# A change to a kernel

A Trainium2 kernel in Tile for eight cores. Each change is traced through the code before it is run; then its result is given, and at the end why.

## The inputs

From the reference program:

~~~python
kernel_name = 'mk_macaron_d1_jaxref_r8_874bb7'
~~~

The reference program's inputs, by name, type and shape, before any split over the cores:

~~~text
L0_attn_x: bfloat16 [4, 512, 128]
L0_attn_attn_W: bfloat16 [128, 256]
L0_attn_attn_b: bfloat16 [256]
L0_attn_freq_W: bfloat16 [256, 64]
L0_attn_freq_b: bfloat16 [64]
L0_attn_out_W: bfloat16 [128, 128]
L0_attn_out_b: bfloat16 [128]
L0_attn_proj_W: bfloat16 [128, 128]
L0_attn_proj_b: bfloat16 [128]
L0_attn_identity: bfloat16 [128]
L0_ffn_norm_weight: bfloat16 [128]
L0_ffn_router_w: bfloat16 [8, 128]
L0_ffn_router_b: bfloat16 [8]
L0_ffn_fc1_w: bfloat16 [8, 512, 128]
L0_ffn_fc1_b: bfloat16 [8, 512]
L0_ffn_fc2_w: bfloat16 [8, 128, 512]
L0_ffn_fc2_b: bfloat16 [8, 128]
~~~

## The kernel

This version passes the check below.

~~~python
import contextlib
import math
import concourse.bass as bass
from concourse import mybir
F32 = mybir.dt.float32
BF = mybir.dt.bfloat16
F16 = mybir.dt.float16
I32 = mybir.dt.int32
I16 = mybir.dt.int16
ALU = mybir.AluOpType
ACT = mybir.ActivationFunctionType
AX = mybir.AxisListType
ALL = [list(range(8))]
PASSES = 5
NJ = 16
NT1 = 17.0
TURN = 65536.0
SCALE = TURN / (2.0 * math.pi)
MAGIC = 12582912.0
def input_shard_spec():
    e8 = ("core_a", "core_b", "hbm")
    return {
        "L0_attn_x": (("core_a", "core_b"), None, None),
        "L0_ffn_fc1_w": (e8, None, None),
        "L0_ffn_fc1_b": (e8, None),
        "L0_ffn_fc2_w": (e8, None, None),
        "L0_ffn_fc2_b": (e8, None),
    }
def kernel(tc, ins, outs):
    nc = tc.nc
    x = ins["L0_attn_x"]
    V, S, G_, P = nc.vector, nc.scalar, nc.gpsimd, nc.tensor
    ET = mybir.EngineType
    LNEXP = "natural_log_exp_and_others"
    msched = contextlib.ExitStack()
    msched.enter_context(tc.manual_schedule(engines={ET.DVE, ET.PE, ET.Activation}))
    S.preload_act_table_set(LNEXP)
    with tc.sbuf_pool(name="sb", bufs=1) as sb:
        def T(name, shape, dt=F32):
            return sb.tile(shape, dt, name=name)
        def bcast(dst, src, pattern, stream, kind="repeat"):
            with tc.collective(replica_groups=ALL, shared_outs=[dst], sems=1, stream=stream) as cc:
                (recv,) = cc.sems
                inc = cc.remote_dma_broadcast_einops(dst, src, remote_sem=recv, **{kind: pattern})
                cc.wait_inc(recv, inc, acquire=[dst])
        def col(ap):
            return ap.rearrange("(p o) -> p o", o=1)
        ones = T("ones", [128, 128], BF)
        V.memset(ones[:], 1.0)
        vpid = V.partition_id()
        par = V.snap(vpid % 2)
        xa = T("xa", [128, 4, 128], BF)
        nc.sync.dma_start(out=xa[:], in_=x[0].rearrange("(p r) c -> p r c", r=4))
        wr8 = T("wr8", [8, 128], BF)
        S.dma_start(out=wr8[:], in_=ins["L0_ffn_router_w"][:, :])
        nw8 = T("nw8", [8, 128], BF)
        nc.sync.dma_start(out=nw8[:], in_=ins["L0_ffn_norm_weight"][:].partition_broadcast(8))
        nw = T("nw", [128, 1], BF)
        nc.sync.dma_start(out=nw[:], in_=col(ins["L0_ffn_norm_weight"][:]))
        f1w = T("f1w", [128, 4, 128], BF)
        S.dma_start(out=f1w[:], in_=ins["L0_ffn_fc1_w"][0].rearrange("(p k) h -> p k h", k=4))
        rb = T("rb", [128, 8], BF)
        nc.sync.dma_start(out=rb[:], in_=ins["L0_ffn_router_b"][:].partition_broadcast(128))
        f2w = T("f2w", [128, 512], BF)
        S.dma_start(out=f2w[:], in_=ins["L0_ffn_fc2_w"][0])
        aw = T("aw", [128, 256], BF)
        nc.sync.dma_start(out=aw[:], in_=ins["L0_attn_attn_W"][:, :])
        ow = T("ow", [128, 128], BF)
        nc.sync.dma_start(out=ow[:], in_=ins["L0_attn_out_W"][:, :])
        wf = T("wf", [128, 2, 64], BF)
        nc.sync.dma_start(out=wf[:], in_=ins["L0_attn_freq_W"][:, :].rearrange("(t c) f -> c t f", t=2))
        f1b = T("f1b", [128, 4], BF)
        nc.sync.dma_start(out=f1b[:], in_=ins["L0_ffn_fc1_b"][0].rearrange("(p k) -> p k", k=4))
        bq = T("bq", [128, 1], BF)
        nc.sync.dma_start(out=bq[:], in_=col(ins["L0_attn_attn_b"][0:128]))
        obc = T("obc", [128, 1], BF)
        nc.sync.dma_start(out=obc[:], in_=col(ins["L0_attn_out_b"][:]))
        idc = T("idc", [128, 1], BF)
        nc.sync.dma_start(out=idc[:], in_=col(ins["L0_attn_identity"][:]))
        fbr = T("fbr", [128, 64], BF)
        nc.sync.dma_start(out=fbr[:], in_=ins["L0_attn_freq_b"][:].partition_broadcast(128))
        f2b = T("f2b", [128, 128], BF)
        nc.sync.dma_start(out=f2b[:], in_=ins["L0_ffn_fc2_b"][0].partition_broadcast(128))
        bv = T("bv", [128, 128], BF)
        nc.sync.dma_start(out=bv[:], in_=ins["L0_attn_attn_b"][128:256].partition_broadcast(128))
        obr = T("obr", [128, 128], BF)
        nc.sync.dma_start(out=obr[:], in_=ins["L0_attn_out_b"][:].partition_broadcast(128))
        pw = T("pw", [128, 128], BF)
        nc.sync.dma_start(out=pw[:], in_=ins["L0_attn_proj_W"][:, :])
        pbr = T("pbr", [128, 128], BF)
        nc.sync.dma_start(out=pbr[:], in_=ins["L0_attn_proj_b"][:].partition_broadcast(128))
        idb = T("idb", [128, 128], BF)
        G_.memset(idb[:], 0.0)
        G_.affine_select(out=idb[:], in_=idb[:], compare_op=ALU.not_equal, fill=1.0,
                         base=0, pattern=[[-1, 128]], channel_multiplier=1)
        id8 = T("id8", [8, 8])
        cen = T("cen", [128, 128], BF)
        nwf = T("nwf", [128, 1])
        f1bf = T("f1bf", [128, 4])
        eps10 = T("eps10", [128, 1])
        eps5 = T("eps5", [128, 1])
        on1 = ones[:]
        row1 = ones[0:1, :]
        wn8 = T("wn8", [8, 128])
        wsum = T("wsum", [8, 2])
        wc8 = T("wc8", [8, 128])
        class Banks:
            def __init__(self, name):
                self.pool = tc.psum_pool(name=name, bufs=1, reuse_waits="tile")
                self.ps = self.pool.__enter__()
            def r(self):
                return self.ps.tile([128, 512], F32, name="r", bufs=2)
            def tr(self, n=128):
                return self.r()[:, 0:n // 2].bitcast(BF)
            def one(self, name):
                return self.ps.tile([128, 512], F32, name=name)
            def close(self):
                self.pool.__exit__(None, None, None)
        B = Banks("psm")
        wrT = T("wrT", [128, 8])
        x0b = T("x0b", [128, 2, 128], BF)
        def stats(tag, xin, mul, eps):
            st = T("st" + tag, [128, 2, 6])
            mv = T("mv" + tag, [128, 2, 2])
            bs = T("bs" + tag, [128, 2])
            rs = T("rs" + tag, [128, 2])
            for t in range(2):
                V.bn_stats(out=st[:, t, :], in_=xin[t])
            for t in range(2):
                V.bn_aggr(out=mv[:, t, :], in_=st[:, t, :])
            S.activation(out=bs[:], in_=mv[:, :, 1], func=ACT.Ln, scale=mul, bias=eps[:, 0:1])
            S.activation(out=rs[:], in_=bs[:], func=ACT.Exp, scale=-0.5)
            return mv, rs
        def front(tag, xin, mv, rs, xt, lbank, tbank, early):
            pk = T("pk" + tag, [128, 16])
            src = lbank[:, 0:16].rearrange("p (t e) -> p t e", t=2)
            xn = T("xn" + tag, [128, 2, 128], BF)
            xall = [T("xall%d" % t + tag, [128, 8, 128], BF) for t in range(2)]
            xTb = [T("xTb%d" % t + tag, [128, 128], BF) for t in range(2)]
            pxn = [None, None]
            def norm(t):
                V.tensor_scalar(out=xn[:, t, :], in0=xin[t], scalar1=mv[:, t, 0:1],
                                scalar2=rs[:, t:t + 1], op0=ALU.subtract, op1=ALU.mult)
            def turn(t):
                pxn[t] = tbank(t)
                return P.transpose(pxn[t], xn[:, t, :], idb[:])
            def send(t):
                V.tensor_copy(xTb[t][:], pxn[t])
                bcast(xall[t][:], xTb[t][:], "R p f -> S p R f", "x%d" % t)
            def logits():
                for t in range(2):
                    l = P.matmul(src[:, t, :], lhsT=xt[t], rhs=wrT[:], start=True, stop=True)
                return l
            lg = T("lg" + tag, [128, 2, 8])
            nmx = T("nmx" + tag, [128, 2])
            ex = T("ex" + tag, [128, 2, 8])
            sm = T("sm" + tag, [128, 2])
            rsm = T("rsm" + tag, [128, 2])
            p = T("p" + tag, [128, 8, 2])
            if early:
                norm(0)
                turn(0)
                norm(1)
                turn(1)
                S.activation(out=e18[:], in_=q18[:], func=ACT.Exp)
                V.tensor_copy(wrT[:], pr)
                V.tensor_copy(nwf[:], nw[:])
                send(0)
                send(1)
                f1trans()
                lastp = logits()
                f2p = f2trans()
                V.tensor_scalar(out=cen[:], in0=idb[:], scalar1=-1.0 / 128, scalar2=None, op0=ALU.add)
            else:
                logits()
            for t in range(2):
                V.scalar_tensor_tensor(out=lg[:, t, :], in0=src[:, t, :], scalar=rs[:, t:t + 1], in1=rb[:],
                                       op0=ALU.mult, op1=ALU.add)
            V.tensor_reduce(out=nmx[:], in_=lg[:], axis=AX.X, op=ALU.max, negate=True)
            if early:
                V.tensor_copy(f2T[:].rearrange("p k f -> p (k f)"), f2p)
            else:
                norm(0)
                norm(1)
                turn(0)
                lastp = turn(1)
            for t in range(2):
                laste = S.activation(out=ex[:, t, :], in_=lg[:, t, :], func=ACT.Exp, bias=nmx[:, t:t + 1])
            V.tensor_reduce(out=sm[:], in_=ex[:], axis=AX.X, op=ALU.add)
            if not early:
                send(0)
            V.reciprocal(out=rsm[:], in_=sm[:])
            lastv = V.tensor_tensor(out=p[:].rearrange("p e t -> p t e"), in0=ex[:],
                                    in1=rsm[:].unsqueeze(2).to_broadcast([128, 2, 8]), op=ALU.mult)
            bcast(pk[:].rearrange("p (r t) -> p r t", t=2), p[:], "R p S t -> S p R t", "z", "rearrange")
            if not early:
                send(1)
            return p, pk, xall, ex, (lastv, laste, lastp)
        x0s = [x0b[:, t, :] for t in range(2)]
        xtA = T("xtA", [128, 256])
        f1T = T("f1T", [128, 4, 128], BF)
        f2T = T("f2T", [128, 4, 128], BF)
        w3 = T("w3", [128, 384], BF)
        wqm = T("wqm", [128, 256], BF)
        wqf, wmf, wvc = wqm[:, 0:128], wqm[:, 128:256], w3[:, 256:384]
        bqf = T("bqf", [128, 128])
        bru = T("bru", [128, 128], BF)
        idr = T("idr", [128, 128], BF)
        win = T("win", [128, 256], BF)
        wf2 = wf[:].rearrange("c t f -> c (t f)")
        i18 = T("i18", [128, 18])
        jp1 = i18[:, 1:17]
        q18 = T("q18", [128, 18])
        r18 = T("r18", [128, 18])
        e18 = T("e18", [128, 18])
        d17 = T("d17", [128, 17])
        dw = T("dw", [128, 16])
        def search(tag, pk, fill):
            bank = B.one("pc")
            pc = bank[:, 0:64]
            thr, lo, w, base = e18[:, 1:17], None, None, None
            for it in range(PASSES):
                def tl(name, n=1):
                    return T("%s%d" % (name, it) + tag, [128, n])
                mk = T("mk%d" % (it % 2) + tag, [128, 16, NJ], BF)
                V.tensor_tensor(out=mk[:], in0=pk[:].unsqueeze(2).to_broadcast([128, 16, NJ]),
                                in1=thr.unsqueeze(1).to_broadcast([128, 16, NJ]), op=ALU.is_ge)
                warm((18, 8, 4, 4, 4)[it], bank[:, 128:256])
                for g in range(4):
                    P.matmul(pc, lhsT=on1, rhs=mk[:, 4 * g:4 * g + 4, :], start=(g == 0), stop=(g == 3))
                if 0 < it < PASSES - 1:
                    wq, base = tl("wq"), tl("base", NJ)
                    V.tensor_scalar(out=wq[:], in0=w[:], scalar1=1.0 / NT1, scalar2=None, op0=ALU.mult)
                    V.scalar_tensor_tensor(out=base[:], in0=jp1, scalar=wq[:, 0:1], in1=lo[:].to_broadcast([128, NJ]),
                                           op0=ALU.mult, op1=ALU.add)
                fill(it)
                cn = tl("cn", NJ)
                V.tensor_reduce(out=cn[:], in_=pc.rearrange("p (i j) -> p j i", i=4), axis=AX.X, op=ALU.add)
                jk, nlo = tl("jk", NJ), tl("lo")
                if it == 0:
                    jk2, nw = tl("jk2", NJ), tl("w")
                    V.scalar_tensor_tensor(out=jk[:], in0=cn[:], scalar=256.0, in1=dw[:],
                                           op0=ALU.is_ge, op1=ALU.mult, accum_out=nw[:])
                    V.scalar_tensor_tensor(out=jk2[:], in0=cn[:], scalar=256.0, in1=d17[:, 0:16],
                                           op0=ALU.is_ge, op1=ALU.mult, accum_out=nlo[:])
                    nthr = tl("thr", NJ)
                    V.scalar_tensor_tensor(out=nthr[:], in0=jp1, scalar=nw[:, 0:1], in1=nlo[:].to_broadcast([128, NJ]),
                                           op0=ALU.mult, op1=ALU.add)
                    w = nw
                else:
                    n = tl("n")
                    V.tensor_scalar(out=jk[:], in0=cn[:], scalar1=256.0, scalar2=None, op0=ALU.is_ge,
                                    op1=ALU.add, accum_out=n[:])
                    if it < PASSES - 1:
                        nthr = tl("thr", NJ)
                        V.scalar_tensor_tensor(out=nthr[:], in0=w[:].to_broadcast([128, NJ]), scalar=n[:, 0:1],
                                               in1=base[:], op0=ALU.mult, op1=ALU.add)
                    V.scalar_tensor_tensor(out=nlo[:], in0=n[:], scalar=w[:, 0:1], in1=lo[:],
                                           op0=ALU.mult, op1=ALU.add)
                    if it < PASSES - 1:
                        w = wq
                lo, thr = nlo, nthr[:]
                yield
            gk = T("gk" + tag, [128, 16], BF)
            V.scalar_tensor_tensor(out=gk[:], in0=pk[:], scalar=lo[:, 0:1], in1=pk[:], op0=ALU.is_ge, op1=ALU.mult)
            gr = T("gr" + tag, [128, 8, 2], BF)
            bcast(gr[:], gk[:].rearrange("p (r t) -> p r t", t=2), "R p S t -> S p R t", "g", "rearrange")
            gkf = T("gkf" + tag, [128, 16])
            V.tensor_copy(gkf[:], gk[:])
            yield gkf, gr
        def ffn(tag, xall, pk, fill):
            hTs = [T("hT%d" % t + tag, [128, 4, 1024], BF) for t in range(2)]
            pys = {}
            def fc1(n):
                t, k = n // 4, n % 4
                ph = B.ps.tile([128, 1024], F32, name="ph", bufs=2)
                for hf in range(2):
                    P.matmul(ph[:, hf * 512:(hf + 1) * 512], lhsT=f1T[:, k, :],
                             rhs=xall[t][:, hf * 4:(hf + 1) * 4, :], start=True, stop=True)
                return S.activation(out=hTs[t][:, k, :], in_=ph[:], func=ACT.Gelu, bias=f1bf[:, k:k + 1])
            def fc2(t, ks):
                gs = (1, 0)
                if ks[0] == 0:
                    if t == 1:
                        ph = B.ps.tile([128, 1024], F32, name="ph", bufs=2)
                    for g in gs:
                        b = B.r()[:] if t == 0 else ph[:, g * 512:(g + 1) * 512]
                        pys[t, g] = b.rearrange("p (r f) -> p r f", r=4)
                        P.matmul(pys[t, g], lhsT=row1, rhs=f2b[0:1].unsqueeze(1).to_broadcast([1, 4, 128]),
                                 start=True, stop=False)
                for k in ks:
                    for g in gs:
                        for i in range(4):
                            r = 4 * g + i
                            P.matmul(pys[t, g][:, i, :], lhsT=hTs[t][:, k, r * 128:(r + 1) * 128], rhs=f2T[:, k, :],
                                     start=False, stop=(k == 3 and i == 3))
            yes = [T("ye%d" % t + tag, [128, 8, 128], BF) for t in range(2)]
            yr = [T("yr%d" % t + tag, [128, 8, 128], BF) for t in range(2)]
            def gated(t, g, eng):
                gv = gkf[:].rearrange("p (r t) -> p r t", t=2)[:, 4 * g:4 * g + 4, t]
                if eng is V:
                    V.tensor_tensor(out=yes[t][:, 4 * g:4 * g + 4, :], in0=pys[t, g],
                                    in1=gv.unsqueeze(2).to_broadcast([128, 4, 128]), op=ALU.mult)
                else:
                    for i in range(4):
                        S.activation(out=yes[t][:, 4 * g + i, :], in_=pys[t, g][:, i, :], func=ACT.Copy,
                                     scale=gv[:, i:i + 1])
            def send(t):
                bcast(yr[t][:], yes[t][:], "R p S f -> S p R f", "y%d" % t, "rearrange")
            sr = search(tag, pk, fill)
            fc1(0)
            fc1(1)
            next(sr)
            fc1(2)
            next(sr)
            fc1(3)
            fc2(0, (0,))
            fc1(4)
            next(sr)
            fc2(0, (1,))
            fc1(5)
            fc2(0, (2,))
            next(sr)
            fc1(6)
            fc2(0, (3,))
            last = fc1(7)
            next(sr)
            fc2(1, (0, 1, 2))
            gkf, gr = next(sr)
            fc2(1, (3,))
            gated(0, 1, V)
            gated(0, 0, V)
            send(0)
            gsum = T("gsum" + tag, [128, 2])
            g2 = T("g2" + tag, [128, 2])
            rg = T("rg" + tag, [128, 2])
            V.tensor_reduce(out=gsum[:], in_=gr[:].rearrange("p e t -> p t e"), axis=AX.X, op=ALU.add)
            V.tensor_scalar(out=g2[:], in0=gsum[:], scalar1=1e-9, scalar2=2.0, op0=ALU.max, op1=ALU.mult)
            V.reciprocal(out=rg[:], in_=g2[:])
            gated(1, 1, S)
            gated(1, 0, V)
            send(1)
            fill(PASSES)
            warm(24, B.one("pw"))
            return yr, rg
        def combine(t, yr, po):
            for e in range(8):
                P.matmul(po, lhsT=idb[:], rhs=yr[t][:, e, :], start=(e == 0), stop=(e == 7))
        def residual(out, po, rg, t, xin):
            V.scalar_tensor_tensor(out=out, in0=po, scalar=rg[:, t:t + 1], in1=xin, op0=ALU.mult, op1=ALU.add)
        def warm(n, bank):
            for _ in range(n):
                P.matmul(bank[:, 0:128], lhsT=on1, rhs=on1, start=True, stop=True)
        wb = B.ps.tile([128, 1024], F32, name="ph", bufs=2)
        warm(21, wb)
        V.memset(eps10[:], 1e-10)
        V.memset(eps5[:], 1e-5)
        G_.iota(i18[:], pattern=[[1, 18]], base=0, channel_multiplier=0, allow_small_or_imprecise_dtypes=True)
        G_.tensor_scalar(out=q18[:], in0=i18[:], scalar1=-1.0, scalar2=16.0, op0=ALU.mult, op1=ALU.add)
        G_.tensor_scalar(out=r18[:], in0=q18[:], scalar1=10.0, scalar2=0.0, op0=ALU.subtract, op1=ALU.max)
        G_.tensor_tensor(out=r18[:], in0=r18[:], in1=r18[:], op=ALU.mult)
        G_.tensor_scalar(out=r18[:], in0=r18[:], scalar1=-3.1, scalar2=None, op0=ALU.mult)
        G_.tensor_scalar(out=q18[:], in0=q18[:], scalar1=-0.5, scalar2=None, op0=ALU.mult)
        G_.tensor_tensor(out=q18[:], in0=q18[:], in1=r18[:], op=ALU.add)
        V.tensor_copy(x0b[:], xa[:].rearrange("p (k r) c -> p k r c", r=2)[:, :, bass.ds(par, 1), :]
                      .rearrange("p k o c -> p k (o c)"))
        pxt = B.tr(256)
        for t in range(2):
            P.transpose(pxt[:, t * 128:(t + 1) * 128], x0s[t], idb[:])
        warm(13, wb)
        S.copy(xtA[:], pxt)
        V.tensor_copy(id8[:], idb[0:8, 0:8])
        mvA, rsA = stats("fA", x0s, 1.0 + 1e-5, eps10)
        V.scalar_tensor_tensor(out=wn8[:], in0=wr8[:], scalar=1.0, in1=nw8[:], op0=ALU.mult, op1=ALU.mult,
                               accum_out=wsum[:, 0:1])
        V.tensor_scalar(out=wsum[:, 1:2], in0=wsum[:, 0:1], scalar1=1.0 / 128, scalar2=None, op0=ALU.mult)
        V.tensor_scalar(out=wc8[:], in0=wn8[:], scalar1=wsum[:, 1:2], scalar2=None, op0=ALU.subtract)
        pr = B.one("pc")[:, 0:8]
        P.transpose(pr, wc8[:], id8[:])
        def f1trans():
            pt = B.one("pc")[:, 0:256].bitcast(BF)
            for k in range(4):
                P.transpose(pt[:, k * 128:(k + 1) * 128], f1w[:, k, :], idb[:])
            S.activation(out=f1T[:].rearrange("p k f -> p (k f)"), in_=pt, func=ACT.Copy, scale=nwf[:, 0:1])
        def f2trans():
            pt = B.tr(512)
            for k in range(4):
                P.transpose(pt[:, k * 128:(k + 1) * 128], f2w[:].rearrange("p (f k) -> p f k", k=4)[:, :, k], idb[:])
            return pt
        pA, pkA, xallA, exA, _ = front("A", x0s, mvA, rsA, [xtA[:, 0:128], xtA[:, 128:256]], B.one("pw"),
                                       lambda t: B.tr(), True)
        pair = vpid // 2
        src01 = [V.snap(9 - 9 * par + 2 * pair), V.snap(7 * par + 2 * pair + 1)]
        gdum = T("gdum", [128, 1])
        S.activation(out=gdum[:], in_=exA[:, 1, 0:1], func=ACT.Gelu)
        V.tensor_tensor(out=d17[:], in0=e18[:, 1:18], in1=e18[:, 0:17], op=ALU.subtract)
        V.tensor_copy(f1bf[:], f1b[:])
        V.tensor_tensor(out=dw[:], in0=d17[:, 1:17], in1=d17[:, 0:16], op=ALU.subtract)
        p3 = B.r()
        P.matmul(p3[:, 0:128], lhsT=aw[:, 0:128], rhs=cen[:], start=True, stop=True)
        P.matmul(p3[:, 128:256], lhsT=ow[:], rhs=idb[:], start=True, stop=True)
        P.matmul(p3[:, 256:384], lhsT=cen[:], rhs=aw[:, 128:256], start=True, stop=True)
        V.tensor_scalar(out=dw[:], in0=dw[:], scalar1=1.001 / NT1, scalar2=None, op0=ALU.mult)
        warm(10, wb)
        tot = T("tot", [128, 128])
        hib = T("hib", [128, 128], BF)
        e4 = T("e4", [128, 2])
        shm = T("shm", [128, 128], BF)
        xid = T("xid", [128, 130], BF)
        win0 = T("win0", [128, 128], BF)
        pbs = []
        def fill(it):
            pb = pbs[0] if pbs else None
            if it == 0:
                pb = B.one("pw")
                pbs.append(pb)
                P.matmul(pb[:, 0:128], lhsT=bq[:].to_broadcast([128, 128]), rhs=wf2, start=True, stop=True)
                P.matmul(pb[:, 128:256], lhsT=obc[:].to_broadcast([128, 128]), rhs=wf2, start=True, stop=True)
                P.matmul(pb[:, 256:320], lhsT=idc[:].to_broadcast([128, 128]), rhs=wf[:, 0, :], start=True, stop=True)
                V.tensor_copy(w3[:], p3[:, 0:384])
            elif it == 1:
                V.memset(idr[:], 0.0)
                V.tensor_scalar(out=bqf[:], in0=pb[:, 0:128], scalar1=SCALE, scalar2=None, op0=ALU.mult)
                V.tensor_scalar(out=tot[:, 0:64], in0=fbr[:], scalar1=SCALE, scalar2=None, op0=ALU.mult)
            elif it == 2:
                V.tensor_scalar(out=bru[:], in0=pb[:, 128:256], scalar1=SCALE, scalar2=None, op0=ALU.mult)
                V.tensor_scalar(out=tot[:, 64:128], in0=fbr[:], scalar1=SCALE, scalar2=TURN / 4, op0=ALU.mult, op1=ALU.add)
            elif it == 3:
                V.tensor_scalar(out=idr[0:1].rearrange("p (h f) -> p h f", h=2),
                                in0=pb[0:1, 256:320].unsqueeze(1).to_broadcast([1, 2, 64]), scalar1=SCALE, scalar2=None,
                                op0=ALU.mult)
                V.tensor_copy(hib[:], tot[:])
            elif it == 4:
                V.tensor_copy(idr[64:65, :], tot[64:65, :])
                V.tensor_tensor(out=idr[96:97, :], in0=tot[96:97, :], in1=hib[96:97, :], op=ALU.subtract)
            elif it == 5:
                p2 = B.one("pc")
                for h in range(2):
                    P.matmul(p2[:, h * 128:(h + 1) * 128], lhsT=w3[:, h * 128:(h + 1) * 128], rhs=wf2, start=True, stop=True)
                V.tensor_scalar(out=wqm[:], in0=p2[:, 0:256], scalar1=SCALE, scalar2=None, op0=ALU.mult)
                V.memset(idr[32:33, :], MAGIC)
                V.memset(e4[:], 0.0)
                V.memset(xid[:], 0.0)
                V.memset(e4[0:1, 0:1], 1.0)
                for i in range(1, 4):
                    V.memset(e4[32 * i:32 * i + 1, 0:2], 1.0)
                V.tensor_copy(xid[:, 1:129], idb[:])
                for h in range(2):
                    V.tensor_scalar(out=win[:, h * 128:(h + 1) * 128], in0=ones[:], scalar1=e4[:, h:h + 1], scalar2=None,
                                    op0=ALU.mult)
                V.tensor_copy(shm[:], xid[:, bass.ds(par, 128)])
                V.tensor_copy(win0[:], win[:, bass.ds(127 + par, 128)])
        yrA, rgA = ffn("A", xallA, pkA, fill)
        S.preload_act_table_set(LNEXP)
        x1 = T("x1", [128, 2, 128])
        x1b = T("x1b", [128, 2, 128], BF)
        x1T = T("x1T", [128, 256], BF)
        ua0 = T("ua0", [128, 2, 64], BF)
        ub0 = T("ub0", [128, 2, 2, 64], BF)
        uall = T("uall", [128, 2, 8, 64], BF)
        vv = T("vv", [128, 2, 128])
        st = T("sta", [128, 2, 6])
        mv = T("mva", [128, 2, 2])
        bs = T("bsa", [128, 2])
        rs = T("rsa", [128, 2])
        pus, pos = [None, None], [None, None]
        for t in range(2):
            pos[t] = B.r()[:, 0:128]
            combine(t, yrA, pos[t])
            residual(x1b[:, t, :], pos[t], rgA, t, x0b[:, t, :])
            pt = B.one("pw" if t else "pc")[:, 0:64].bitcast(BF)
            P.transpose(pt, x1b[:, t, :], idb[:])
            S.copy(x1T[:, t * 128:(t + 1) * 128], pt)
            V.bn_stats(out=st[:, t, :], in_=x1b[:, t, :])
            V.bn_aggr(out=mv[:, t, :], in_=st[:, t, :])
            S.activation(out=bs[:, t:t + 1], in_=mv[:, t, 1:2], func=ACT.Ln, bias=eps5[:, 0:1])
            S.activation(out=rs[:, t:t + 1], in_=bs[:, t:t + 1], func=ACT.Exp, scale=-0.5)
            pu = B.ps.tile([128, 1024], F32, name="ph", bufs=2)
            pus[t] = pu
            P.matmul(pu[:, 0:128], lhsT=x1T[:, t * 128:(t + 1) * 128], rhs=wqf, start=True, stop=True)
            P.matmul(pu[:, 512:640], lhsT=x1T[:, t * 128:(t + 1) * 128], rhs=wvc, start=True, stop=True)
            V.scalar_tensor_tensor(out=ua0[:, t, :], in0=pu[:, 0:64], scalar=rs[:, t:t + 1], in1=bqf[:, 0:64],
                                   op0=ALU.mult, op1=ALU.add)
            bcast(uall[:, t], ua0[:, t, :], "R p f -> S p R f", "u%d" % t)
            if t == 0:
                warm(8, B.one("pc"))
                residual(x1[:, 0, :], pos[0], rgA, 0, x0b[:, 0, :])
        for t in range(2):
            V.scalar_tensor_tensor(out=ub0[:, t], in0=pus[t][:, 64:128].unsqueeze(1).to_broadcast([128, 2, 64]),
                                   scalar=rs[:, t:t + 1], in1=bqf[:, 64:128].unsqueeze(1).to_broadcast([128, 2, 64]),
                                   op0=ALU.mult, op1=ALU.add)
        residual(x1[:, 1, :], pos[1], rgA, 1, x0b[:, 1, :])
        for t in range(2):
            V.scalar_tensor_tensor(out=vv[:, t, :], in0=pus[t][:, 512:640], scalar=rs[:, t:t + 1], in1=bv[:],
                                   op0=ALU.mult, op1=ALU.add)
        sdum = T("sdum", [128, 1])
        S.activation(out=sdum[:], in_=rs[:, 0:1], func=ACT.Sin, scale=1e-6)
        msched.close()
        B.close()
        xd = T("xd", [128, 2, 128])
        xl = T("xl", [128, 2, 128])
        def upper(a, t):
            return a[:, t, :].bitcast(BF).rearrange("p (n two) -> p n two", two=2)[:, :, 1]
        for t in range(2):
            G_.tensor_tensor(out=xd[:, t, :], in0=x1[:, t, :], in1=upper(x1, t), op=ALU.subtract)
            G_.tensor_tensor(out=xl[:, t, :], in0=xd[:, t, :], in1=upper(xd, t), op=ALU.subtract)
        uap = T("uap", [128, 2, 2, 64], BF)
        upr = uall[:].rearrange("p t r f -> p (t r) f")
        for t in range(2):
            V.tensor_copy(uap[:, t], upr[:, bass.ds(src01[t], 1), :].to_broadcast([128, 2, 64]))
        def half(u, a):
            return u[:, a].rearrange("p d f -> p (d f)")
        pse_pool = tc.psum_pool(name="pse", bufs=1, reuse_waits="tile")
        pse = pse_pool.__enter__()
        U, D, R, pzz, ppx, ppt = ([None, None] for _ in range(6))
        xt2 = [T("xt2%d" % t, [128, 128]) for t in range(2)]
        nxt = [None, None]
        def const(step, t):
            pf = pse.tile([128, 128], F32, name="pf%d" % t, bufs=2)[:]
            if step == 0:
                w = win0[:] if t == 0 else win[:, 128:256]
            else:
                sh = (1 - t) if step == 1 else 1 << (step - 2)
                w = win[:, 128 - sh:256 - sh]
            P.matmul(pf, lhsT=idr[:], rhs=w, start=True, stop=False)
            nxt[t] = pf
        yT = T("yT", [128, 2, 128], BF)
        with tc.manual_schedule(engines={ET.PE, ET.Activation, ET.DVE}):
            for t in range(2):
                const(0, t)
            for step in range(9):
                newU, newD = [None, None], [None, None]
                for t in range(2):
                    pf = nxt[t]
                    if step == 0:
                        P.matmul(pf, lhsT=half(ub0, t), rhs=idb[:], start=False, stop=False)
                        P.matmul(pf, lhsT=half(uap, t), rhs=(shm if t == 0 else idb)[:], start=False, stop=True)
                    else:
                        src, sh = (1 - t, 1 - t) if step == 1 else (t, 1 << (step - 2))
                        P.matmul(pf, lhsT=half(U[t], 1), rhs=D[t][:], start=False, stop=False)
                        P.matmul(pf[:, sh:128], lhsT=half(U[src], 0), rhs=D[src][:, 0:128 - sh], start=False, stop=True)
                    zz = pse.tile([128, 128], F32, name="zz%d" % t)[:]
                    P.matmul(zz, lhsT=row1, rhs=obr[0:1, :], start=True, stop=False)
                    uu = pse.tile([128, 128], F32, name="uu%d" % t)[:]
                    P.matmul(uu, lhsT=row1, rhs=(bru if step < 8 else pbr)[0:1, :], start=True, stop=False)
                    if step == 8:
                        for a in (x1, xd, xl):
                            P.matmul(uu, lhsT=idb[:], rhs=upper(a, t), start=False, stop=False)
                    s = sb.tile([128, 128], BF, name="s%d" % t, bufs=2)
                    low = pf.bitcast(I16).rearrange("p (n two) -> p n two", two=2)[:, :, 0]
                    lsin = S.activation(out=s[:], in_=low, func=ACT.Sin, scale=2.0 * math.pi / TURN * (1.0 - 2e-7))
                    P.matmul(zz, lhsT=s[:], rhs=ow[:], start=False, stop=True)
                    pzz[t] = zz
                    if step < 8:
                        P.matmul(uu, lhsT=s[:], rhs=wmf, start=False, stop=True)
                        const(step + 1, t)
                        us = sb.tile([128, 2, 2, 64], BF, name="us%d" % t, bufs=2)
                        S.copy(us[:], uu.rearrange("p (a f) -> p a f", a=2).unsqueeze(2).to_broadcast([128, 2, 2, 64]))
                        newU[t] = us
                    else:
                        ppx[t] = uu
                    m = sb.tile([128, 1], F32, name="m%d" % t, bufs=2)
                    V.tensor_reduce(out=m[:], in_=zz, axis=AX.X, op=ALU.max, apply_absolute_value=True)
                    me = sb.tile([128, 1], F32, name="me%d" % t, bufs=2)
                    V.tensor_scalar(out=me[:], in0=m[:], scalar1=1e-6, scalar2=None, op0=ALU.add)
                    r = sb.tile([128, 1], F32, name="r%d" % t, bufs=2)
                    V.reciprocal(out=r[:], in_=me[:])
                    R[t] = r
                    if step < 8:
                        d = sb.tile([128, 128], BF, name="d%d" % t, bufs=2)
                        V.tensor_scalar(out=d[:], in0=idb[:], scalar1=r[:, 0:1], scalar2=None, op0=ALU.mult)
                        newD[t] = d
                    else:
                        yy = T("yy%d" % t, [128, 128], BF)
                        V.scalar_tensor_tensor(out=yy[:], in0=zz, scalar=r[:, 0:1], in1=vv[:, t, :],
                                               op0=ALU.mult, op1=ALU.mult)
                        pzz[t] = yy
                U, D = newU, newD
            S.preload_act_table_set(LNEXP)
            pyt = [None, None]
            for t in range(2):
                ppt[t] = pse.tile([128, 128], F32, name="pf%d" % t, bufs=2)[:]
                P.matmul(ppt[t], lhsT=pbr[0:1, :], rhs=row1, start=True, stop=False)
                for a in (x1, xd, xl):
                    P.matmul(ppt[t], lhsT=upper(a, t), rhs=idb[:], start=False, stop=False)
                pyt[t] = pse.tile([128, 128], F32, name="pf%d" % t, bufs=2)[:, 0:64].bitcast(BF)
                P.transpose(pyt[t], pzz[t][:], idb[:])
            for t in range(2):
                S.copy(yT[:, t, :], pyt[t])
                P.matmul(ppx[t], lhsT=yT[:, t, :], rhs=pw[:], start=False, stop=True)
                P.matmul(ppt[t], lhsT=pw[:], rhs=yT[:, t, :], start=False, stop=True)
            for t in range(2):
                S.copy(xt2[t][:], ppt[t])
            mvB, rsB = stats("fB", ppx, 1.0 + 1e-5, eps10)
            pB, pkB, xallB, exB, lastsB = front("B", ppx, mvB, rsB, [xt2[0][:], xt2[1][:]],
                                                pse.tile([128, 128], F32, name="zz0"),
                                                lambda t: pse.tile([128, 128], F32, name="pf%d" % t, bufs=2)[:, 0:64].bitcast(BF),
                                                False)
        x2 = T("x2", [128, 2, 128])
        with tc.issue_after(lastsB[1].ins):
            for t in range(2):
                S.copy(x2[:, t, :], ppx[t])
        gdum2 = T("gdum2", [128, 1])
        S.activation(out=gdum2[:], in_=exB[:, 1, 0:1], func=ACT.Gelu)
        pse_pool.__exit__(None, None, None)
        B = Banks("psn")
        x3 = T("x3", [128, 2, 128], BF)
        with tc.manual_schedule(engines={ET.DVE, ET.PE, ET.Activation}):
            yrB, rgB = ffn("B", xallB, pkB, lambda it: None)
            for t in range(2):
                po = B.r()[:, 0:128]
                combine(t, yrB, po)
                residual(x3[:, t, :], po, rgB, t, x2[:, t, :])
        B.close()
        ov = outs[0].rearrange("b (p k r) c -> p b k (r c)", k=2, r=2)
        for t in range(2):
            every = T("every%d" % t, [128, 8, 128], BF)
            bcast(every[:], x3[:, t, :], "R p f -> S p R f", "o%d" % t)
            ev = every[:].rearrange("p (b r) c -> p b (r c)", r=2)
            for h in range(2):
                (nc.sync if h else nc.scalar).dma_start(out=ov[:, 2 * h:2 * h + 2, t, :], in_=ev[:, 2 * h:2 * h + 2])
~~~

## The check

Each version is built for the chip and then run in the instruction-level simulator with its race detector on. The run must end, and the outputs must be finite and agree with the reference within bounds. A version can fail by a data race, a semaphore race, a deadlock, NaN or inf, wrong values, a read of memory that it has not written, or a refusal by the build. The simulator fills memory that was never written with NaN and refuses most reads of bytes that still belong to an earlier tile. Tile gives a tile its slot at its first write; tiles of one tag take their slots in the order in which the code first writes them, while other ready work may be reordered; a deadlock over slots is found when the kernel is built.

## Change 1, to the kernel above

~~~diff
--- before.py
+++ after.py
@@ -24,7 +24,6 @@
         "L0_ffn_fc1_w": (e8, None, None),
         "L0_ffn_fc1_b": (e8, None),
         "L0_ffn_fc2_w": (e8, None, None),
-        "L0_ffn_fc2_b": (e8, None),
     }
 def kernel(tc, ins, outs):
     nc = tc.nc
@@ -79,8 +78,8 @@
         nc.sync.dma_start(out=idc[:], in_=col(ins["L0_attn_identity"][:]))
         fbr = T("fbr", [128, 64], BF)
         nc.sync.dma_start(out=fbr[:], in_=ins["L0_attn_freq_b"][:].partition_broadcast(128))
-        f2b = T("f2b", [128, 128], BF)
-        nc.sync.dma_start(out=f2b[:], in_=ins["L0_ffn_fc2_b"][0].partition_broadcast(128))
+        f2b = T("f2b", [8, 128], BF)
+        nc.sync.dma_start(out=f2b[:], in_=ins["L0_ffn_fc2_b"][:, :])
         bv = T("bv", [128, 128], BF)
         nc.sync.dma_start(out=bv[:], in_=ins["L0_attn_attn_b"][128:256].partition_broadcast(128))
         obr = T("obr", [128, 128], BF)
@@ -225,7 +224,7 @@
                 mk = T("mk%d" % (it % 2) + tag, [128, 16, NJ], BF)
                 V.tensor_tensor(out=mk[:], in0=pk[:].unsqueeze(2).to_broadcast([128, 16, NJ]),
                                 in1=thr.unsqueeze(1).to_broadcast([128, 16, NJ]), op=ALU.is_ge)
-                warm((18, 8, 4, 4, 4)[it], bank[:, 128:256])
+                warm((18, 8, 0, 0, 0)[it], bank[:, 128:256])
                 for g in range(4):
                     P.matmul(pc, lhsT=on1, rhs=mk[:, 4 * g:4 * g + 4, :], start=(g == 0), stop=(g == 3))
                 if 0 < it < PASSES - 1:
@@ -278,33 +277,20 @@
                     P.matmul(ph[:, hf * 512:(hf + 1) * 512], lhsT=f1T[:, k, :],
                              rhs=xall[t][:, hf * 4:(hf + 1) * 4, :], start=True, stop=True)
                 return S.activation(out=hTs[t][:, k, :], in_=ph[:], func=ACT.Gelu, bias=f1bf[:, k:k + 1])
-            def fc2(t, ks):
-                gs = (1, 0)
-                if ks[0] == 0:
-                    if t == 1:
-                        ph = B.ps.tile([128, 1024], F32, name="ph", bufs=2)
-                    for g in gs:
-                        b = B.r()[:] if t == 0 else ph[:, g * 512:(g + 1) * 512]
-                        pys[t, g] = b.rearrange("p (r f) -> p r f", r=4)
-                        P.matmul(pys[t, g], lhsT=row1, rhs=f2b[0:1].unsqueeze(1).to_broadcast([1, 4, 128]),
-                                 start=True, stop=False)
-                for k in ks:
-                    for g in gs:
-                        for i in range(4):
-                            r = 4 * g + i
-                            P.matmul(pys[t, g][:, i, :], lhsT=hTs[t][:, k, r * 128:(r + 1) * 128], rhs=f2T[:, k, :],
-                                     start=False, stop=(k == 3 and i == 3))
+            def fc2(t, k):
+                if k == 0:
+                    pys[t] = [B.r() for g in range(2)]
+                for g in range(2):
+                    for i in range(4):
+                        r = 4 * g + i
+                        P.matmul(pys[t][g][:, i * 128:(i + 1) * 128], lhsT=hTs[t][:, k, r * 128:(r + 1) * 128],
+                                 rhs=f2T[:, k, :], start=(k == 0 and i == 0), stop=(k == 3 and i == 3))
             yes = [T("ye%d" % t + tag, [128, 8, 128], BF) for t in range(2)]
             yr = [T("yr%d" % t + tag, [128, 8, 128], BF) for t in range(2)]
-            def gated(t, g, eng):
-                gv = gkf[:].rearrange("p (r t) -> p r t", t=2)[:, 4 * g:4 * g + 4, t]
-                if eng is V:
-                    V.tensor_tensor(out=yes[t][:, 4 * g:4 * g + 4, :], in0=pys[t, g],
-                                    in1=gv.unsqueeze(2).to_broadcast([128, 4, 128]), op=ALU.mult)
-                else:
-                    for i in range(4):
-                        S.activation(out=yes[t][:, 4 * g + i, :], in_=pys[t, g][:, i, :], func=ACT.Copy,
-                                     scale=gv[:, i:i + 1])
+            def quarter(t, g):
+                return yes[t][:, 4 * g:4 * g + 4, :], pys[t][g][:].rearrange("p (r f) -> p r f", r=4)
+            def gv(t, g):
+                return gkf[:].rearrange("p (r t) -> p r t", t=2)[:, 4 * g:4 * g + 4, t]
             def send(t):
                 bcast(yr[t][:], yes[t][:], "R p S f -> S p R f", "y%d" % t, "rearrange")
             sr = search(tag, pk, fill)
@@ -314,38 +300,54 @@
             fc1(2)
             next(sr)
             fc1(3)
-            fc2(0, (0,))
+            fc2(0, 0)
             fc1(4)
+            fc2(0, 1)
             next(sr)
-            fc2(0, (1,))
+            fc2(0, 2)
             fc1(5)
-            fc2(0, (2,))
+            fc2(0, 3)
+            fc1(6)
             next(sr)
-            fc1(6)
-            fc2(0, (3,))
+            for g in range(2):
+                dst, src = quarter(0, g)
+                V.tensor_copy(dst, src)
+            send(0)
+            fc2(1, 0)
             last = fc1(7)
+            fc2(1, 1)
             next(sr)
-            fc2(1, (0, 1, 2))
+            fc2(1, 2)
             gkf, gr = next(sr)
-            fc2(1, (3,))
-            gated(0, 1, V)
-            gated(0, 0, V)
-            send(0)
+            fc2(1, 3)
+            dst, src = quarter(1, 0)
+            for i in range(4):
+                S.activation(out=dst[:, i, :], in_=src[:, i, :], func=ACT.Copy, scale=gv(1, 0)[:, i:i + 1])
+            dst, src = quarter(1, 1)
+            V.tensor_tensor(out=dst, in0=src, in1=gv(1, 1).unsqueeze(2).to_broadcast([128, 4, 128]), op=ALU.mult)
+            send(1)
+            dg = T("dg" + tag, [128, 2, 128, 4], BF)
+            for h in range(2):
+                V.tensor_tensor(out=dg[:, h], in0=i8[:],
+                                in1=gr[:, 4 * h:4 * h + 4, 0].unsqueeze(1).to_broadcast([128, 128, 4]), op=ALU.mult)
+            pg = B.tr(256)[0:8]
+            for t in range(2):
+                P.transpose(pg[:, t * 128:(t + 1) * 128], gr[:, :, t], idb[:])
+            grT = T("grT" + tag, [8, 256], BF)
+            V.tensor_copy(grT[:], pg)
             gsum = T("gsum" + tag, [128, 2])
             g2 = T("g2" + tag, [128, 2])
             rg = T("rg" + tag, [128, 2])
             V.tensor_reduce(out=gsum[:], in_=gr[:].rearrange("p e t -> p t e"), axis=AX.X, op=ALU.add)
             V.tensor_scalar(out=g2[:], in0=gsum[:], scalar1=1e-9, scalar2=2.0, op0=ALU.max, op1=ALU.mult)
             V.reciprocal(out=rg[:], in_=g2[:])
-            gated(1, 1, S)
-            gated(1, 0, V)
-            send(1)
+            def combine(t, po):
+                P.matmul(po, lhsT=grT[:, t * 128:(t + 1) * 128], rhs=f2b[:], start=True, stop=False)
+                for e in range(8):
+                    P.matmul(po, lhsT=(idb[:] if t else dg[:, e // 4, :, e % 4]), rhs=yr[t][:, e, :],
+                             start=False, stop=(e == 7))
             fill(PASSES)
-            warm(24, B.one("pw"))
-            return yr, rg
-        def combine(t, yr, po):
-            for e in range(8):
-                P.matmul(po, lhsT=idb[:], rhs=yr[t][:, e, :], start=(e == 0), stop=(e == 7))
+            return combine, rg
         def residual(out, po, rg, t, xin):
             V.scalar_tensor_tensor(out=out, in0=po, scalar=rg[:, t:t + 1], in1=xin, op0=ALU.mult, op1=ALU.add)
         def warm(n, bank):
@@ -396,11 +398,12 @@
         V.tensor_tensor(out=d17[:], in0=e18[:, 1:18], in1=e18[:, 0:17], op=ALU.subtract)
         V.tensor_copy(f1bf[:], f1b[:])
         V.tensor_tensor(out=dw[:], in0=d17[:, 1:17], in1=d17[:, 0:16], op=ALU.subtract)
-        p3 = B.r()
+        p3 = B.one("pw")
         P.matmul(p3[:, 0:128], lhsT=aw[:, 0:128], rhs=cen[:], start=True, stop=True)
         P.matmul(p3[:, 128:256], lhsT=ow[:], rhs=idb[:], start=True, stop=True)
         P.matmul(p3[:, 256:384], lhsT=cen[:], rhs=aw[:, 128:256], start=True, stop=True)
         V.tensor_scalar(out=dw[:], in0=dw[:], scalar1=1.001 / NT1, scalar2=None, op0=ALU.mult)
+        V.tensor_copy(w3[:], p3[:, 0:384])
         warm(10, wb)
         tot = T("tot", [128, 128])
         hib = T("hib", [128, 128], BF)
@@ -412,45 +415,50 @@
         def fill(it):
             pb = pbs[0] if pbs else None
             if it == 0:
+                V.memset(scl[:], SCALE)
+                poolconst()
+            elif it == 1:
                 pb = B.one("pw")
                 pbs.append(pb)
                 P.matmul(pb[:, 0:128], lhsT=bq[:].to_broadcast([128, 128]), rhs=wf2, start=True, stop=True)
                 P.matmul(pb[:, 128:256], lhsT=obc[:].to_broadcast([128, 128]), rhs=wf2, start=True, stop=True)
                 P.matmul(pb[:, 256:320], lhsT=idc[:].to_broadcast([128, 128]), rhs=wf[:, 0, :], start=True, stop=True)
-                V.tensor_copy(w3[:], p3[:, 0:384])
-            elif it == 1:
-                V.memset(idr[:], 0.0)
+            elif it == 2:
                 V.tensor_scalar(out=bqf[:], in0=pb[:, 0:128], scalar1=SCALE, scalar2=None, op0=ALU.mult)
-                V.tensor_scalar(out=tot[:, 0:64], in0=fbr[:], scalar1=SCALE, scalar2=None, op0=ALU.mult)
-            elif it == 2:
+            elif it == 3:
                 V.tensor_scalar(out=bru[:], in0=pb[:, 128:256], scalar1=SCALE, scalar2=None, op0=ALU.mult)
-                V.tensor_scalar(out=tot[:, 64:128], in0=fbr[:], scalar1=SCALE, scalar2=TURN / 4, op0=ALU.mult, op1=ALU.add)
-            elif it == 3:
+            elif it == 4:
                 V.tensor_scalar(out=idr[0:1].rearrange("p (h f) -> p h f", h=2),
                                 in0=pb[0:1, 256:320].unsqueeze(1).to_broadcast([1, 2, 64]), scalar1=SCALE, scalar2=None,
                                 op0=ALU.mult)
-                V.tensor_copy(hib[:], tot[:])
-            elif it == 4:
-                V.tensor_copy(idr[64:65, :], tot[64:65, :])
-                V.tensor_tensor(out=idr[96:97, :], in0=tot[96:97, :], in1=hib[96:97, :], op=ALU.subtract)
             elif it == 5:
-                p2 = B.one("pc")
+                p2 = B.one("pw")
                 for h in range(2):
                     P.matmul(p2[:, h * 128:(h + 1) * 128], lhsT=w3[:, h * 128:(h + 1) * 128], rhs=wf2, start=True, stop=True)
                 V.tensor_scalar(out=wqm[:], in0=p2[:, 0:256], scalar1=SCALE, scalar2=None, op0=ALU.mult)
-                V.memset(idr[32:33, :], MAGIC)
-                V.memset(e4[:], 0.0)
-                V.memset(xid[:], 0.0)
-                V.memset(e4[0:1, 0:1], 1.0)
-                for i in range(1, 4):
-                    V.memset(e4[32 * i:32 * i + 1, 0:2], 1.0)
-                V.tensor_copy(xid[:, 1:129], idb[:])
-                for h in range(2):
-                    V.tensor_scalar(out=win[:, h * 128:(h + 1) * 128], in0=ones[:], scalar1=e4[:, h:h + 1], scalar2=None,
-                                    op0=ALU.mult)
                 V.tensor_copy(shm[:], xid[:, bass.ds(par, 128)])
                 V.tensor_copy(win0[:], win[:, bass.ds(127 + par, 128)])
-        yrA, rgA = ffn("A", xallA, pkA, fill)
+        i8 = T("i8", [128, 128, 4], BF)
+        scl = T("scl", [128, 1])
+        def poolconst():
+            G_.memset(idr[:], 0.0)
+            G_.memset(idr[32:33, :], MAGIC)
+            G_.memset(e4[:], 0.0)
+            G_.memset(e4[0:1, 0:1], 1.0)
+            for i in range(1, 4):
+                G_.memset(e4[32 * i:32 * i + 1, 0:2], 1.0)
+            G_.memset(xid[:], 0.0)
+            G_.tensor_scalar(out=tot[:, 0:64], in0=fbr[:], scalar1=scl[:, 0:1], scalar2=None, op0=ALU.mult)
+            G_.tensor_scalar(out=tot[:, 64:128], in0=fbr[:], scalar1=scl[:, 0:1], scalar2=TURN / 4, op0=ALU.mult, op1=ALU.add)
+            G_.tensor_copy(hib[:], tot[:])
+            G_.tensor_copy(idr[64:65, :], hib[64:65, :])
+            G_.tensor_tensor(out=idr[96:97, :], in0=tot[96:97, :], in1=hib[96:97, :], op=ALU.subtract)
+            G_.tensor_copy(xid[:, 1:129], idb[:])
+            for h in range(2):
+                G_.tensor_scalar(out=win[:, h * 128:(h + 1) * 128], in0=ones[:], scalar1=e4[:, h:h + 1], scalar2=None,
+                                 op0=ALU.mult)
+            G_.tensor_copy(i8[:], idb[:].unsqueeze(2).to_broadcast([128, 128, 4]))
+        combineA, rgA = ffn("A", xallA, pkA, fill)
         S.preload_act_table_set(LNEXP)
         x1 = T("x1", [128, 2, 128])
         x1b = T("x1b", [128, 2, 128], BF)
@@ -466,7 +474,7 @@
         pus, pos = [None, None], [None, None]
         for t in range(2):
             pos[t] = B.r()[:, 0:128]
-            combine(t, yrA, pos[t])
+            combineA(t, pos[t])
             residual(x1b[:, t, :], pos[t], rgA, t, x0b[:, t, :])
             pt = B.one("pw" if t else "pc")[:, 0:64].bitcast(BF)
             P.transpose(pt, x1b[:, t, :], idb[:])
@@ -606,10 +614,10 @@
         B = Banks("psn")
         x3 = T("x3", [128, 2, 128], BF)
         with tc.manual_schedule(engines={ET.DVE, ET.PE, ET.Activation}):
-            yrB, rgB = ffn("B", xallB, pkB, lambda it: None)
+            combineB, rgB = ffn("B", xallB, pkB, lambda it: None)
             for t in range(2):
                 po = B.r()[:, 0:128]
-                combine(t, yrB, po)
+                combineB(t, po)
                 residual(x3[:, t, :], po, rgB, t, x2[:, t, :])
         B.close()
         ov = outs[0].rearrange("b (p k r) c -> p b k (r c)", k=2, r=2)
~~~

### Trace

1. The hunks, in order.
 - The shard spec drops `L0_ffn_fc2_b`.
 - `f2b` becomes [8,128], loaded from all eight rows.
 - Warm counts for passes 2 to 4 become 0 (bank `pc`).
 - `fc2` puts both halves of both t in tag `r` with no bias matmul. `start` is set on `k == 0 and i == 0`.
 - t=0 is copied ungated and sent before the gates exist; t=1 is gated by ACT and V.
 - New `dg`, `pg` (tag `r`) and `grT`; `combine` moves inside `ffn`; the `warm(24, ...)` on `pw` goes.
 - `p3` moves to `pw`, with the `w3` copy earlier.
 - Fills shift by one pass, `p2` moves to `pw`, and constants move to GpSimd in `poolconst`. New `i8` and `scl`.
 - Call sites use `combineA` and `combineB`.

2. Bias shape. Does `ins["L0_ffn_fc2_b"][:, :]` fit [8,128]? The removed entry split dim 0 eight ways and the old code took row `[0]` of 128 values, so the unsplit tensor is [8,128]. No other read of `f2b` remains except `rhs=f2b[:]`, K=8 on partitions 0 to 7, matching `grT[:, ...]` with K=8.

3. Written bits in `fc2`. Each `B.r()` is one 2 KiB bank. At k=0, i=0 the matmul has start and writes columns 0:128 on 128 partitions. i=1,2,3 have no start and write columns 128:512. Could they add to stale data? The Trainium skill's PSUM page says a first matmul clears the bits of the whole bank on every quadrant it writes, and a later one without the flag overwrites where the bit is clear. M=128 covers four quadrants, so i=1..3 overwrite. At k=1 all bits are set and all four add. At k=3 the sums are complete. g=0 and g=1 are separate banks, so neither start clears the other. This closes.

4. Order of `fc1` and `fc2`. `fc1(n)` makes t=n//4, k=n%4. `fc2(0,0)` follows `fc1(3)`; `fc2(0,3)` needs n=3; `fc2(1,0)` follows `fc1(6)` and needs n=4; `fc2(1,1)` needs n=5; `fc2(1,3)` follows `fc1(7)`. Every `hTs` slice has an earlier writer. The six `next(sr)` calls match five passes plus the gate yield.

5. Slots of tag `r` (two). Before `ffn`: `pxt`, two `pxn`, `f2p`, all read by V or ACT earlier in program order. `pys[0]` takes both. `fc2(1, 0)` needs them back: the readers are the two `V.tensor_copy(dst, src)`, traced before it, which need only `fc2(0, 3)`, earlier on PE. V's pass-3 work before those copies needs count matmuls already earlier on PE. No cycle there.
 `pg` takes the slot of `pys[1][0]`, freed by the four ACT copies, or that of `pys[1][1]`, freed by V's multiply; these need `gkf` from V and `fc2(1, 3)`, both earlier. The two `po` take the slots that the other `pys[1]` tile and `pg` leave, freed by the ACT copies or V's multiply and by `V.tensor_copy(grT[:], pg)`. In phase A both `pos` stay live and no later `r` is asked for. In phase B the same sequence repeats with nothing longer lived.

6. Tag `pw` (one slot). Sequence: logits bank, `p3`, `pb`, `p2`, then `pt` at t=1. Logits are read by the two `lg` ops before `p3`. `p3` is read by the `w3` copy, now before `ffn`, and `pb` is written in `fill(1)`. `pb` is last read in `fill(4)`; `p2` comes in `fill(5)`. `p2` is read by `wqm` before `pt`. In phase B `pw` is not used. The tag total stays 2+1+1+4 = 8 banks.

7. Tag `pc`: with warm count 0, bank columns 128:256 are just not rewritten; nothing reads them. The count matmuls start at g=0 themselves. The later `pc` tile for `pt` follows the search's last reduce.

8. Gating algebra. `dg[p,h,q,e]` is identity[p,q] times gr[p,4h+e,0]. `lhsT = dg[:, e // 4, :, e % 4]` is [128,128] with step 4, so the product is gr[q,e,0]·yr[q,e,f]. e=0 uses h=0 column 0; e=5 uses h=1 column 1; e=7 uses h=1 column 3. For t=1, the identity sums values the sender gated with `gkf`. Does the gate match its expert? Both `gr` and `yr` use the same S/R exchange, indexed by source core, so yes. The bias term is the sum of gr·b over e, replacing the old gate times (hW+b); the division by 2·gsum stays in `rg`. An unselected token has a gate of 0 times a finite y. Rounding differs only at bf16 level.

9. `pg` transposes: bf16 input gr[:, :, t] is [128,8], output [8,128] bf16, unit step, even count, start 4-byte aligned. That is the form in which the PSUM page has each element land at its own address. Only partitions 0:8 are written and only those are read.

10. Collectives. Can `y0`, now sent before `g`, meet an earlier wait? Each has its own stream name. Phase B's `y0` follows search passes that need every core's phase B `z`, and each core sends that only after consuming phase A's `yr` and the `u` exchange. `yrA` and `yrB` are distinct tiles. `gr` arrives by `g`, which needs only the search; no core's search waits on `y0`. V reaching `dg` waits for peers, and the peers' `g` sends precede their own such waits.

11. GpSimd constants. All operands (`idr`, `e4`, `xid`, `tot`, `hib`, `win`, `i8`, `idb`, `ones`, `fbr`, `scl`) are SBUF, so the ban on GpSimd in PSUM is respected; the PSUM reads (`bqf`, `bru`, `idr[0:1]`) remain on V. `scl` is written by V before `poolconst()`. `idr[:]` is cleared before rows 32, 64, 96 on the same engine and before V's row 0 in `fill(4)`; Tile orders that write-after-write across engines. Row 64 now copies `hib` instead of `tot`: `idr` is bf16, so the value is the same rounding. Row 96 is tot minus hib as before. `shm` and `win0` are written by V after `xid` and `win` in trace order, with `par` still a V register. Per-core staleness: each op reads the same partitions it wrote, so no Q7 core reads another's output.

12. Names: `i8`, `scl` and `poolconst` are bound before `ffn("A", ...)` runs; `gkf` is bound before `gv` is called; `pbs[0]` exists from `fill(1)` and is used from `fill(2)`. SBUF growth is about 4 KiB for `dg`, 1 KiB each for `i8` and the two `grT`, a small growth.

13. Nothing found leads to a failure. The riskiest new access is the startless writes of `fc2` at k=0, i=1..3, closed by the bank-wide clear from `start=(k == 0 and i == 0)`; next is the `r` rotation through `pg`, closed by the readers traced before it. The forecast is a pass, with residual doubt on GpSimd operand forms and accuracy.

Verdict before the run: it passes the check (chance of passing: 83 in 100).

### Result

The version passed the check.

## Why change 1 passed

A near version read memory that it had not written, or went out of bounds:

~~~text
concourse.bass_interp.WorkerFailure: Worker process crashed during simulation: 2 (exit code 1), 3 (exit code 1), 4 (exit code 1), 5 (exit code 1), 6 (exit code 1), 8 (exit code 1)
Worker 2 raised RuntimeError: Attempt to read data for sbuf tensor scl_333 (id: 78) accessed memory that's uninitialized
(The other workers' errors are in this exception's `raised`, and on stderr.)
~~~

From that version to this one:

~~~diff
--- before.py
+++ after.py
@@ -417,4 +417,5 @@
             if it == 0:
                 V.memset(scl[:], SCALE)
+                poolconst()
             elif it == 1:
                 pb = B.one("pw")
@@ -440,21 +441,22 @@
         i8 = T("i8", [128, 128, 4], BF)
         scl = T("scl", [128, 1])
-        G_.memset(idr[:], 0.0)
-        G_.memset(idr[32:33, :], MAGIC)
-        G_.memset(e4[:], 0.0)
-        G_.memset(e4[0:1, 0:1], 1.0)
-        for i in range(1, 4):
-            G_.memset(e4[32 * i:32 * i + 1, 0:2], 1.0)
-        G_.memset(xid[:], 0.0)
-        G_.tensor_scalar(out=tot[:, 0:64], in0=fbr[:], scalar1=scl[:, 0:1], scalar2=None, op0=ALU.mult)
-        G_.tensor_scalar(out=tot[:, 64:128], in0=fbr[:], scalar1=scl[:, 0:1], scalar2=TURN / 4, op0=ALU.mult, op1=ALU.add)
-        G_.tensor_copy(hib[:], tot[:])
-        G_.tensor_copy(idr[64:65, :], hib[64:65, :])
-        G_.tensor_tensor(out=idr[96:97, :], in0=tot[96:97, :], in1=hib[96:97, :], op=ALU.subtract)
-        G_.tensor_copy(xid[:, 1:129], idb[:])
-        for h in range(2):
-            G_.tensor_scalar(out=win[:, h * 128:(h + 1) * 128], in0=ones[:], scalar1=e4[:, h:h + 1], scalar2=None,
-                             op0=ALU.mult)
-        G_.tensor_copy(i8[:], idb[:].unsqueeze(2).to_broadcast([128, 128, 4]))
+        def poolconst():
+            G_.memset(idr[:], 0.0)
+            G_.memset(idr[32:33, :], MAGIC)
+            G_.memset(e4[:], 0.0)
+            G_.memset(e4[0:1, 0:1], 1.0)
+            for i in range(1, 4):
+                G_.memset(e4[32 * i:32 * i + 1, 0:2], 1.0)
+            G_.memset(xid[:], 0.0)
+            G_.tensor_scalar(out=tot[:, 0:64], in0=fbr[:], scalar1=scl[:, 0:1], scalar2=None, op0=ALU.mult)
+            G_.tensor_scalar(out=tot[:, 64:128], in0=fbr[:], scalar1=scl[:, 0:1], scalar2=TURN / 4, op0=ALU.mult, op1=ALU.add)
+            G_.tensor_copy(hib[:], tot[:])
+            G_.tensor_copy(idr[64:65, :], hib[64:65, :])
+            G_.tensor_tensor(out=idr[96:97, :], in0=tot[96:97, :], in1=hib[96:97, :], op=ALU.subtract)
+            G_.tensor_copy(xid[:, 1:129], idb[:])
+            for h in range(2):
+                G_.tensor_scalar(out=win[:, h * 128:(h + 1) * 128], in0=ones[:], scalar1=e4[:, h:h + 1], scalar2=None,
+                                 op0=ALU.mult)
+            G_.tensor_copy(i8[:], idb[:].unsqueeze(2).to_broadcast([128, 128, 4]))
         combineA, rgA = ffn("A", xallA, pkA, fill)
         S.preload_act_table_set(LNEXP)
~~~

The order that could most easily break is between `scl` and its readers on GpSimd. `V.memset(scl[:], SCALE)` stands in `fill(0)`, which runs only when `search` is first advanced inside `ffn("A", xallA, pkA, fill)`. The two operations that write `tot` take `scalar1=scl[:, 0:1]`. Here they sit in `poolconst`, and `fill(0)` calls it on the line after the memset, so the write is traced first and the dependence on it is recorded.

In the near version the same GpSimd lines stood inline before the `ffn` call. They were traced before any writer of `scl` existed, and Tile could only treat the later memset as a write after a read. The message says that a read of `scl_333` "accessed memory that's uninitialized", which fits: the only differing lines are the wrapping into `poolconst` and its call.

The deciding rule comes from the code's trace order and the message: a tile's writer must be traced before its reader. The closure itself is safe, since `i8` and `scl` are bound before `ffn` runs. The PSUM side also holds: the start matmul at `k == 0 and i == 0` covers all 128 partitions and clears its bank's bits.

The trace in hindsight. Step 11 decided it with "`scl` is written by V before `poolconst()`"; step 13 ranked other accesses as riskiest. Step 11 is false in "no Q7 core reads another's output". Cores are counted from the operand's start partition: `hib[:]` puts partition 64 on core 4, while `hib[64:65, :]` is read by core 0; `tot[96:97, :]` was written by core 6 and is read by core 0. Rows 32, 64 and 96 of `idr` and `e4`, rewritten on GpSimd, likewise change core; row 0 of `e4` stays on core 0. The passing version has these pairs; for the read of `hib[64:65, :]` right after `hib[:]` is written, the Trainium skill's GPSIMD engine reference asks for a semaphore wait, and the printed lines do not show whether Tile emits one. Chip: not run. The result settles the doubts over GpSimd operand forms and accuracy for this check.

To carry over. When constant set-up moves to another engine and its scalar is filled inside a callback, check that the callback's write is traced before the moved reads. For GpSimd operations on single rows, count the Q7 cores from the operand's start partition.
